# A change to a kernel

A Trainium2 kernel in raw Bass. Each change is traced through the code before it is run; then its result is given, and at the end why.

## The inputs

From the reference program:

~~~python
kernel_name = 'mk_macaron_d2_jaxref_r4_3aaf96'
~~~

The reference program's inputs, by name, type and shape:

~~~text
L0_attn_x: float32 [8, 512, 256]
L0_attn_Wq: float32 [256, 256]
L0_attn_Wk: float32 [256, 256]
L0_attn_Wv: float32 [512, 256]
L0_attn_Wg: float32 [512, 256]
L0_attn_Wgk1: float32 [32, 256]
L0_attn_Wgk2: float32 [256, 32]
L0_attn_bgk2: float32 [256]
L0_attn_Wout: float32 [256, 512]
L0_attn_rms_w: float32 [128]
L0_ffn_w12: float32 [8, 512, 256]
L0_ffn_w3: float32 [8, 256, 256]
L0_ffn_shared_w1: float32 [1024, 256]
L0_ffn_shared_w2: float32 [1024, 256]
L0_ffn_shared_w3: float32 [256, 1024]
L0_ffn_router_w: float32 [8, 256]
L0_ffn_expert_bias: float32 [8]
L1_attn_w_qkv: float32 [768, 256]
L1_attn_b_qkv: float32 [768]
L1_attn_w_out: float32 [256, 256]
L1_attn_b_out: float32 [256]
L1_ffn_W1: float32 [1024, 256]
L1_ffn_b1: float32 [1024]
L1_ffn_W2: float32 [256, 1024]
L1_ffn_b2: float32 [256]
~~~

## The kernel

This version passes the check below. Parts that the changes do not touch are left out, as marked.

~~~python
from contextlib import ExitStack
import concourse.bass as bass
from concourse import mybir
P = 128
D = 256
KT = D // P
NSEQ, SEQ = 8, 512
TPS = SEQ // P
EPS = 1e-5
WS = 64.0
HS = 16.0
NE, HE = 8, 256
HSH = 1024
SU, EU = HSH // P, HE // P
TOPK = 2
REGION = NSEQ * SEQ + P
TILES = NSEQ * SEQ * TOPK // P + NE - 1
TILES += -TILES % 4
DUMP = TILES - NSEQ * SEQ * TOPK // P
ROWS = NE * REGION + DUMP * P
FF = 1024
FU = FF // P
PRODS = 4
RELUS = 4
H, DK, DV = 4, 64, 128
GPAIR = H // 2
LOW = 32
GATE_NORM = 32.0
AH, AD = 16, 16
PAD = 16
QB, KB = 32, 64
NB = SEQ // QB
BPT = P // QB
HG = AH // 4
VF = NB // 2 + 1
VF_FIRST = 5
MASKED = -1e30
ALU = mybir.AluOpType
ACT = mybir.ActivationFunctionType
AX = mybir.AxisListType
# ... lines 41 to 43 left out
LATER = {"w_up": KT * NE * 2 * HE, "w_dn": NE * EU * D, "g_qk": KT * 2 * H * DK, "g_v": KT * H * DV,
         "g_g": KT * H * DV, "g_k1": KT * LOW, "g_k2": H * DK, "a_o": KT * D}
LPS = 2
LCH = sum(LATER.values()) // (NSEQ * LPS)
# ... lines 48 to 50 left out
SUBLAYERS = ("ffn0", "gla", "ffn0", "l1ffn", "win", "l1ffn")
CONST_COLS = {"ident": 128, "ones": 128, "causal": 128, "cumref": 128, "after": 128, "ends": 2, "tri": NE * NE,
              "window": 64, "edge": 2, "heads": 8, "iota": TILES, "regions": NE}
def const_at(name):
    at = 0
    for n, w in CONST_COLS.items():
        if n == name:
            return slice(at, at + w)
        at += w
NCONST = sum(CONST_COLS.values())
def ds(at, n):
    return bass.ds(at, n)
def build(nc, T, out):
    ctx = ExitStack()
    with ctx:
        def sb(name, shape, dt=F32):
            return ctx.enter_context(nc.sbuf_tensor(name, shape, dt))
        def sem(name):
            return ctx.enter_context(nc.semaphore(name))
# ... lines 70 to 73 left out
        def const(name):
            return consts[:, const_at(name)]
        ident = const("ident")
        def pair(name, cols, rows=P):
            return sb(name + "_hi", [rows, cols], F16), sb(name + "_lo", [rows, cols], F16)
# ... lines 79 to 85 left out
        def later_at(name, rows=P):
            at = 0
            for n, w in LATER.items():
                if n == name:
                    return later[0][0:rows, at:at + w], later[1][0:rows, at:at + w]
                at += w
# ... lines 92 to 114 left out
        XW = SEQ + 2 * PAD
        xt_hi = sb("xt_hi", [P, 2, KT, XW], F16)
        xt_lo = sb("xt_lo", [P, 2, KT, XW], F16)
        TOK = slice(PAD, PAD + SEQ)
        WORK = 44416
        work = sb("work", [P, WORK // 4])
        class Carve:
            def __init__(self, base=None):
                self.base = work if base is None else base
                self.room = (4 if base is None else 2) * self.base.shape[1]
                self.at = 0
# ... lines 126 to 141 left out
        ps = ctx.enter_context(nc.psum_tensor("ps", [P, 8, 512], F32))
# ... lines 143 to 146 left out
        NST = 4
# ... lines 148 to 160 left out
        def names(prefix, text):
            return {n: sem(f"{prefix}_{n}") for n in text.split()}
        S = []
        for n, kind in enumerate(SUBLAYERS):
            text = {
# ... lines 166 to 171 left out
                "gla": "t_ready t_hi t_lo qk_ready qk_copied logits_ready lb_ready soft_step g_ready v_ready v_copied "
                       "kt_ready cum_ready exps_ready q_ready k_ready kdec_ready at_ready masked st_ready s_step "
                       "gate_ready gate_done o_ready sq_ready ss_ready orstd_step orstd_ready og_ready ogt_ready "
                       "ogt_hi ogt_lo y_ready y_taken",
# ... lines 176 to 184 left out
        def earlier(n):
            return SUBLAYERS[:n].count("ffn0")
        SPLIT = [("w_sh1", wsh1, KT * HSH), ("w_sh2", wsh2, KT * HSH), ("w_r", wr, KT * NE), ("w_sh3", wsh3, SU * D),
                 ("g_o", go, H * D), ("a_qkv", aqkv, KT * 3 * D)]
        FIRST = 4
        CH = 2048
        TERN = [("w_1", w1q), ("w_2", w2q)]
# ... lines 192 to 194 left out
        def load_of(m):
            return m if m < FIRST else m + len(TERN)
        def load_done(eng, m):
            eng.wait_ge(staged[m % NST], 16 * (m // NST + 1))
        def staging_left(eng):
            eng.wait_ge(w_lo_done, len(SPLIT))
            eng.wait_ge(tern, 10)
        def ffn0_space():
# ... lines 203 to 210 left out
            m.silu, m.prod = r([2, SEQ]), r([PRODS, SEQ])
            m.scores, m.biased, m.mask, m.rank, m.row = (r([TPS, NE]) for _ in range(5))
            m.beats, m.ties = r([TPS, NE, NE]), r([TPS, NE, NE])
            m.onehot, m.picked = r([TOPK, TPS * NE]), r([TOPK, TPS * NE])
# ... lines 215 to 223 left out
        def later_stage(m):
            return yg[:, :, :].rearrange("p t d -> p (t d)")[:, 0:LCH], m.tile_x.rearrange("p v d -> p (v d)")[:, 0:LCH]
        def yg_buffers(n):
            if "ffn0" in SUBLAYERS[n:]:
                return [yg[:, :, :]]
            at = Carve(wup[0])
            return [at([TPS, D]), at([TPS, D])]
        def is_last(g):
            return isinstance(g, int) and g == NSEQ - 1
        def after_ffn0(n):
            return n > 0 and SUBLAYERS[n - 1] == "ffn0"
        def l1ffn_space():
            r = Carve()
            return r([2, FU, SEQ], F16), r([2, FU, SEQ], F16), r([RELUS, SEQ])
# ... lines 238 to 274 left out
        STORE_LAG = 6
        expert_x = nc.dram_tensor("expert_x", (ROWS, D + 1), F32, kind="Internal").ap()
        expert_y = nc.dram_tensor("expert_y", (TILES * P, D), F32, kind="Internal").ap()
        GB = (3, 4, 5, 6)
        QKB = (0, 1, 2, 7)
        SB = (2, 7, 0, 1)
        block = ctx.enter_context(nc.Block())
        def each_sequence(eng, body, peel=False):
            with eng.Fori(0, NSEQ // 2 - peel) as i:
                for u in range(2):
                    body(2 * i + u, u)
            if peel:
                for u in range(2):
                    body(NSEQ - 2 + u, u)
        def each_tile(eng, step, depth):
            def has_of(i):
                return lambda back: 0 <= i - back < TILES
            first = 8
            for i in range(first):
                step(i, i // 4, i % 4, has_of(i))
            with eng.Fori(first // 4, TILES // 4) as b:
                for u in range(4):
                    step(4 * b + u, b, u, lambda back: True)
            for i in range(TILES, TILES + depth):
                step(i, i // 4, i % 4, has_of(i))
        def skewed(eng, step):
            step(0, 0, True, False)
            with eng.Fori(0, NSEQ // 2 - 1) as i:
                step(2 * i + 1, 1, True, True)
                step(2 * i + 2, 0, True, True)
            step(NSEQ - 1, 1, True, True)
            step(NSEQ, 0, False, True)
# ... lines 307 to 340 left out
                def step(i, b, u, has):
                    if has(0):
                        row = sp.value_load(m.table[0:1, ds(i, 1)], min_val=0, max_val=ROWS - P)
                        if not isinstance(i, int) or i >= 4:
                            sp.wait_ge(s["tile_prod"], i - 3 + T0)
                        sp.dma_start(m.tile_x[:, u, :], expert_x[ds(row, P), :]).then_inc(s[f"tile_in{u}"], 16)
                    if has(STORE_LAG):
                        j, v = i - STORE_LAG, (u - STORE_LAG) % 4
                        sp.wait_ge(s["tile_y"], j + 1 + T0)
                        sp.dma_start(expert_y[ds(j * P, P), :], m.t_y[:, v, :]).then_inc(s[f"tile_out{v}"], 16)
# ... lines 351 to 365 left out
            def rstd_of(m):
                pool.wait_ge(mv_ready, m + 1)
                nc.gpsimd.tensor_tensor(rstd[:], mv[:, :, 1], eps[:], ALU.add).then_inc(rstd_step, 1)
                pool.wait_ge(rstd_step, m + 3)
                nc.gpsimd.tensor_tensor(rstd[:], rstd[:], neghalf[:, 0:TPS], ALU.pow).then_inc(rstd_ready, 1)
            def work_left(n):
                if n:
                    pool.wait_ge(x_updated, N0(n))
                else:
                    staging_left(pool)
# ... lines 376 to 390 left out
            def gathers(n):
                for v in range(4):
                    pool.wait_ge(S[n - 1][f"tile_out{v}"], 4 * TILES * (1 + earlier(n - 1)))
                gather(n - 1, 0, 0, yg_buffers(n))
                rstd_of(N0(n))
                gather(n - 1, 1, 1, yg_buffers(n))
            def more_gathers(n, g, u):
                if after_ffn0(n) and not (isinstance(g, int) and g >= NSEQ - 2):
                    gather(n - 1, g + 2, u, yg_buffers(n))
            def l1ffn(n):
                s = S[n]
                def body(g, u):
                    pool.wait_ge(xn_ready, g + N0(n) + 1)
                    for t in range(TPS):
                        ins = nc.gpsimd.tensor_tensor(x[:, ds(g * TPS + t, 1), :], x[:, ds(g * TPS + t, 1), :],
                                                      b2_row[:, None, :], ALU.add)
                    ins.then_inc(s["bias_added"], 1)
                    rstd_of(g + N0(n) + 1)
                    more_gathers(n, g, u)
                each_sequence(pool, body, after_ffn0(n))
# ... lines 411 to 432 left out
            def gla(n):
                s, m = S[n], gla_space()
                work_left(n)
                nc.gpsimd.memset(m.qz, 0.0).then_inc(s["q_ready"], 2)
                def body(g, u):
                    rstd_of(g + N0(n) + 1)
                    more_gathers(n, g, u)
                    pool.wait_ge(s["ss_ready"], g * TPS + TPS)
                    nc.gpsimd.tensor_tensor(m.orstd, m.ss, eps[:, None, :].broadcast_to([P, TPS, H]), ALU.add).then_inc(s["orstd_step"], 1)
                    pool.wait_ge(s["orstd_step"], g + 1)
                    nc.gpsimd.tensor_tensor(m.orstd, m.orstd, neghalf.rearrange("p (a b) -> p a b", b=H), ALU.pow).then_inc(s["orstd_ready"], 1)
                each_sequence(pool, body, after_ffn0(n))
# ... lines 445 to 483 left out
            def halves_hi(which):
                for m in which:
                    name, dst, n = SPLIT[m]
                    load_done(act, load_of(m))
                    nc.scalar.activation(dst[0][:, 0:n], stage[:, load_of(m) % NST, 0:n], ACT.Copy,
                                         scale=rms_col if name == "g_o" else WS).then_inc(w_hi_done, 1)
            def later_hi(m, g, v):
                act.wait_ge(later_in[v], 16 * (g + 1))
                nc.scalar.activation(later[0][:, ds((g * LPS + v) * LCH, LCH)], later_stage(m)[v], ACT.Copy,
                                     scale=WS).then_inc(later_hi_done, 1)
            def xt_hi_of(m, u):
                act.wait_ge(pt_ready, m + 1)
                nc.scalar.activation(xt_hi[:, u, :, TOK], ps[:, 0:KT, :], ACT.Copy).then_inc(xt_hi_ready, 1)
# ... lines 497 to 500 left out
                    def hi(k):
                        act.wait_ge(s["prod_ready"], (g + G0) * SU + k + 3)
                        if k == 0:
                            act.wait_ge(s["y_ready"], (g + G0) * 2 + 2)
                        nc.scalar.activation(m.h_hi[:, k, :], m.prod[:, k % PRODS, :], ACT.Copy).then_inc(s["h_hi_ready"], 1)
# ... lines 506 to 548 left out
                    def hi(k):
                        act.wait_ge(s["relu_ready"], g * FU + k + 1)
                        if k == 0:
                            act.wait_ge(s["y_ready"], g * 2 + 2)
                        nc.scalar.activation(h_hi[:, u, k, :], relu[:, k % RELUS, :], ACT.Copy).then_inc(s["h_hi_ready"], 1)
# ... lines 554 to 567 left out
                def low_queries_keys(g, first=False):
                    act.wait_ge(s["t_ready"], g + 1)
                    nc.scalar.activation(m.t_hi[0:LOW], ps[0:LOW, 2, :], ACT.Copy, scale=1 / WS).then_inc(s["t_hi"], 1)
                    for j in range(2 * GPAIR):
                        act.wait_ge(s["qk_ready"], g * 2 * GPAIR + j + 1)
                        if j == GPAIR and not first:
                            act.wait_ge(s["ss_ready"], g * TPS)
                        dst, p = (m.q, j) if j < GPAIR else (m.k, j - GPAIR)
                        nc.scalar.activation(dst[:, p], ps[:, QKB[j], :], ACT.Copy,
                                             scale=(DK ** -0.5 if j < GPAIR else 1.0) / WS).then_inc(s["qk_copied"], 1)
# ... lines 578 to 613 left out
                def queries_keys(g):
                    for j in range(2 * KT):
                        act.wait_ge(s["qk_ready"], g * 2 * KT + j + 1)
                        f = j % KT
                        dst, b = (m.q[:, f], bq_col) if j < KT else (m.k[:, f, TOK], bk_col)
                        nc.scalar.activation(dst, ps[:, 2 + j, :], ACT.Identity, bias=b[:, f:f + 1],
                                             scale=1 / WS).then_inc(s["qk_copied"], 1)
# ... lines 621 to 638 left out
                def ct_hi(s, m, g, t):
                    act.wait_ge(s["ct_ready"], g * TPS + t + 3)
                    nc.scalar.activation(m.c_hi[:, :, t * P:(t + 1) * P], ps[:, 1, 0:KT * P].rearrange("p (f q) -> p f q", f=KT),
                                         ACT.Copy).then_inc(s["ct_hi"], 1)
# ... lines 643 to 655 left out
        def _(dve):
            def halves_lo(which):
                for m in which:
                    name, dst, n = SPLIT[m]
                    dve.wait_ge(w_hi_done, m + 1)
                    nc.vector.scalar_tensor_tensor(out=dst[1][:, 0:n], in0=stage[:, load_of(m) % NST, 0:n],
                                                   scalar=rms_col if name == "g_o" else WS, in1=dst[0][:, 0:n],
                                                   op0=ALU.mult, op1=ALU.subtract).then_inc(w_lo_done, 1)
            def later_lo(m, g, v):
                at = ds((g * LPS + v) * LCH, LCH)
                dve.wait_ge(later_hi_done, g * LPS + v + 1)
                nc.vector.scalar_tensor_tensor(out=later[1][:, at], in0=later_stage(m)[v], scalar=WS, in1=later[0][:, at],
                                               op0=ALU.mult, op1=ALU.subtract).then_inc(later_lo_done, 1)
# ... lines 669 to 686 left out
            def ln_stats(m, at):
                for t in range(TPS):
                    ins = nc.vector.bn_stats(stats[:, t, :], x[:, ds(at + t, 1), :].rearrange("p a d -> p (a d)"))
                ins.then_inc(ln_step, 1)
                dve.wait_ge(ln_step, m + 1)
                dve.sem_inc(stood, 1)
                for t in range(TPS):
                    ins = nc.vector.bn_aggr(mv[:, t, :], stats[:, t, :])
                ins.then_inc(mv_ready, 1)
            def ln_scale(m, at, first=False):
                dve.wait_ge(mv_ready, m + 1)
                dve.wait_ge(rstd_ready, m + 1)
                if not first:
                    dve.wait_ge(pt_ready, m)
                for t in range(TPS):
                    ins = nc.vector.tensor_scalar(xn[:, t, 0:D], x[:, ds(at + t, 1), :].rearrange("p a d -> p (a d)"),
                                                  mv[:, t, 0:1], rstd[:, t:t + 1], ALU.subtract, ALU.mult)
                ins.then_inc(xn_ready, 1)
            def xt_lo_of(m, u):
                dve.wait_ge(xt_hi_ready, m + 1)
                nc.vector.tensor_tensor(xt_lo[:, u, :, TOK], ps[:, 0:KT, :], xt_hi[:, u, :, TOK], ALU.subtract).then_inc(xt_lo_ready, 1)
            def next_at(g):
                return ((g + 1) % NSEQ) * TPS
            def integer_rows(n, q, u):
                nc.vector.tensor_scalar(gather_rows[:, u], expert_rows[:, :, ds(q * TPS, TPS)], 0.0, None,
                                        ALU.add).then_inc(S[n]["rows_step"], 1)
            def combine(n, q, u):
                s, G0 = S[n], earlier(n) * NSEQ
                dve.wait_ge(s["gathered0"], 16 * TPS * (q + 1 + G0))
                dve.wait_ge(s["gathered1"], 16 * TPS * (q + 1 + G0))
                integer_rows(n, q + 2, u)
                b = yg_buffers(n + 1)
                xs = x[:, ds(q * TPS, TPS), :]
                nc.vector.tensor_tensor(xs, xs, b[u % len(b)], ALU.add).then_inc(s["combined"], 1)
                dve.wait_ge(s["combined"], q + 1 + G0)
                dve.sem_inc(stood, 1)
            def next_stats(n, g, u):
                if after_ffn0(n) and not is_last(g):
                    combine(n - 1, g + 1, 1 - u)
                ln_stats(g + N0(n) + 1, next_at(g))
            def ffn0(n):
# ... lines 728 to 731 left out
                GSTEPS, TAB_STEPS = 13, 20
# ... lines 733 to 742 left out
                def body(g, u):
                    step = [0]
                    def link(ins):
                        step[0] += 1
                        ins.then_inc(s["gate_step"], 1)
                        dve.wait_ge(s["gate_step"], (g + G0) * GSTEPS + step[0])
                    def choose():
# ... lines 750 to 757 left out
                        link(nc.vector.tensor_reduce(m.rank, m.beats, AX.X, ALU.add))
                        nc.vector.tensor_scalar(m.mask, m.rank, float(TOPK), None, ALU.is_lt).then_inc(s["mask_ready"], 1)
                        for r in range(TOPK):
                            ins = nc.vector.tensor_scalar(m.onehot[:, r], m.rank.rearrange("p t e -> p (t e)"), float(r), None,
# ... lines 762 to 782 left out
                    def lo(k):
                        dve.wait_ge(s["h_hi_ready"], (g + G0) * SU + k + 1)
                        nc.vector.tensor_tensor(m.h_lo[:, k, :], m.prod[:, k % PRODS, :], m.h_hi[:, k, :],
                                                ALU.subtract).then_inc(s["h_lo_ready"], 1)
                    def take(half):
                        dve.wait_ge(s["y_ready"], (g + G0) * 2 + half + 3)
                        xs = x[:, ds(g * TPS + 2 * half, 2), :]
                        nc.vector.scalar_tensor_tensor(out=xs, in0=ps[:, 6 + half, :].rearrange("p (t d) -> p t d", t=2),
                                                       scalar=0.5 / (WS * HS), in1=xs, op0=ALU.mult,
                                                       op1=ALU.add).then_inc(s["y_taken"], 1)
# ... lines 793 to 822 left out
                    def link(ins):
                        done[0] += 1
                        ins.then_inc(s["tab_step"], 1)
                        dve.wait_ge(s["tab_step"], done[0] + earlier(n) * TAB_STEPS)
# ... lines 827 to 886 left out
                        if not isinstance(j, int) or j >= 4:
                            dve.wait_ge(s[f"tile_out{v}"], 16 * (b - (1 if u < 3 else 0)) + 4 * T0)
                        nc.vector.tensor_scalar(m.t_y[:, v], ps[:, 6 + v % 2, 0:D], 0.5 / (WS * HS), None,
                                                ALU.mult).then_inc(s["tile_y"], 1)
                each_tile(dve, step, 3)
                dve.wait_ge(s["tile_y"], TILES + T0)
                dve.sem_inc(x_updated, NSEQ)
                combine(n, 0, 0)
                ln_stats(N0(n + 1), 0)
                ln_scale(N0(n + 1), 0)
                xt_lo_of(N0(n + 1), 0)
            def l1ffn(n):
                s = S[n]
                h_hi, h_lo, relu = l1ffn_space()
                dve.sem_inc(s["h_lo_ready"], RELUS)
                dve.sem_inc(s["y_taken"], 2)
                def step(g, u, up, down):
                    if up:
                        up_part(g, u)
                    if down:
                        down_part(g - 1, u, up)
                    else:
                        xt_lo_of(g + N0(n) + 1, 1 - u)
                def up_part(g, u):
                    for k in range(FU):
                        dve.wait_ge(s["h_hi_ready"], g * FU + k + 1)
                        nc.vector.tensor_tensor(h_lo[:, u, k, :], relu[:, k % RELUS, :], h_hi[:, u, k, :],
                                                ALU.subtract).then_inc(s["h_lo_ready"], 1)
                        if k == 0:
                            next_stats(n, g, u)
                        if k == 4:
                            ln_scale(g + N0(n) + 1, next_at(g))
                def down_part(g, u, next_one):
                    for half in range(2):
                        if half and next_one:
                            xt_lo_of(g + N0(n) + 2, 1 - u)
                        dve.wait_ge(s["y_ready"], g * 2 + half + 5)
                        dve.wait_ge(s["bias_added"], g + 1)
                        xs = x[:, ds(g * TPS + 2 * half, 2), :]
                        nc.vector.scalar_tensor_tensor(out=xs, in0=ps[:, 6 + half, :].rearrange("p (t d) -> p t d", t=2),
                                                       scalar=0.5, in1=xs, op0=ALU.mult, op1=ALU.add).then_inc(s["y_taken"], 1)
                    dve.wait_ge(s["y_taken"], g * 2 + 4)
                    dve.sem_inc(x_updated, 1)
                skewed(dve, step)
            def gla(n):
                s, m = S[n], gla_space()
                dve.sem_inc(s["y_taken"], 2)
                def low(g):
                    dve.wait_ge(s["t_hi"], g + 1)
                    nc.vector.scalar_tensor_tensor(out=m.t_lo[0:LOW], in0=ps[0:LOW, 2, :], scalar=1 / WS, in1=m.t_hi[0:LOW],
                                                   op0=ALU.mult, op1=ALU.subtract).then_inc(s["t_lo"], 1)
                def body(g, u):
                    step = [0]
                    def link(ins):
                        step[0] += 1
                        ins.then_inc(s["s_step"], 1)
                        dve.wait_ge(s["s_step"], g * (1 + 2 * TPS) + step[0])
                    for j, b in enumerate((2, 7)):
                        dve.wait_ge(s["logits_ready"], g * 2 + j + 1)
                        nc.vector.scalar_tensor_tensor(
                            out=m.lb[:, 2 * j:2 * j + 2], in0=ps[:, b, :].rearrange("p (t d) -> p t d", t=2), scalar=1 / WS,
                            in1=bgk_row[:, None, :].broadcast_to([P, 2, H * DK]), op0=ALU.mult, op1=ALU.add).then_inc(s["lb_ready"], 1)
                    next_stats(n, g, u)
                    dve.wait_ge(s["soft_step"], g * 3 + 3)
                    nc.vector.scalar_tensor_tensor(out=m.lb, in0=m.lb, scalar=0.0, in1=m.soft, op0=ALU.min,
                                                   op1=ALU.subtract).then_inc(s["g_ready"], 1)
                    ln_scale(g + N0(n) + 1, next_at(g))
                    dve.wait_ge(s["exps_ready"], g * 4 + 2)
                    for j, b in enumerate((2, 7)):
                        dve.wait_ge(s["kt_ready"], g * 2 + j + 1)
                        sl = m.soft[:, 2 * j:2 * j + 2]
                        nc.vector.scalar_tensor_tensor(out=sl, in0=ps[:, b, :].rearrange("p (t d) -> p t d", t=2), scalar=1 / WS,
                                                       in1=sl, op0=ALU.mult, op1=ALU.mult).then_inc(s["kdec_ready"], 1)
                    xt_lo_of(g + N0(n) + 1, 1 - u)
                    dve.wait_ge(s["exps_ready"], g * 4 + 3)
                    for h in range(2):
                        sl = slice(h * DK, (h + 1) * DK)
                        nc.vector.tensor_tensor(m.qz[sl, :, h], m.q[sl], m.up[sl], ALU.mult).then_inc(s["q_ready"], 1)
                    dve.wait_ge(s["exps_ready"], g * 4 + 4)
                    nc.vector.tensor_tensor(m.k, m.k, m.down, ALU.mult).then_inc(s["k_ready"], 1)
                    dve.wait_ge(s["q_ready"], g * 2 + 4)
                    link(nc.vector.memset(m.s, 0.0))
                    for c in range(TPS):
                        for p in range(GPAIR):
                            ins = nc.vector.tensor_scalar(m.states[:, c, p], m.s[:, p], m.ends[:, p, c, 0:1], None, ALU.mult)
                        link(ins)
                        dve.wait_ge(s["st_ready"], g * TPS + c + 1)
                        for p in range(GPAIR):
                            for h in range(2):
                                sl = slice(h * DK, (h + 1) * DK)
                                at = (2 * p + h) * DV
                                ins = nc.vector.scalar_tensor_tensor(
                                    out=m.s[sl, p], in0=m.s[sl, p], scalar=m.ends[sl, p, c, 1:2],
                                    in1=ps[sl, SB[c], at:at + DV], op0=ALU.mult, op1=ALU.add)
                        link(ins)
                        dve.wait_ge(s["at_ready"], g * TPS + c + 1)
                        nc.vector.tensor_tensor(m.att[:, c].rearrange("p (h t) -> p h t", h=H), ps[:, GB[c], :].rearrange("p (h t) -> p h t", h=H),
                                                const("causal")[:, None, :].broadcast_to([P, H, P]), ALU.mult).then_inc(s["masked"], 1)
                    for c in range(TPS):
                        dve.wait_ge(s["sq_ready"], g * TPS + c + 1)
                        nc.vector.tensor_reduce(m.ss[:, c], m.squares[:, c % 2].rearrange("p (h e) -> p h e", h=H), AX.X,
                                                ALU.add).then_inc(s["ss_ready"], 1)
                    if not is_last(g):
                        low(g + 1)
                    dve.wait_ge(s["orstd_ready"], g + 1)
                    dve.wait_ge(s["gate_done"], g * TPS + TPS)
                    for c in range(TPS):
                        for h in range(H):
                            sl = slice(h * DV, (h + 1) * DV)
                            ins = nc.vector.scalar_tensor_tensor(out=m.gate[:, c, sl], in0=ps[:, GB[c], sl],
                                                                 scalar=m.orstd[:, c, h:h + 1], in1=m.gate[:, c, sl],
                                                                 op0=ALU.mult, op1=ALU.mult)
                        ins.then_inc(s["og_ready"], 1)
                    for c in range(TPS):
                        dve.wait_ge(s["ogt_hi"], g * TPS + c + 1)
                        nc.vector.tensor_tensor(m.o_lo[:, c].rearrange("p h t -> p (h t)"), ps[:, SB[c], :],
                                                m.o_hi[:, c].rearrange("p h t -> p (h t)"), ALU.subtract).then_inc(s["ogt_lo"], 1)
                    for half in range(2):
                        dve.wait_ge(s["y_ready"], g * 2 + half + 1)
                        xs = x[:, ds(g * TPS + 2 * half, 2), :]
                        nc.vector.scalar_tensor_tensor(out=xs, in0=ps[:, 3 + half, :].rearrange("p (t d) -> p t d", t=2),
                                                       scalar=1 / WS, in1=xs, op0=ALU.mult, op1=ALU.add).then_inc(s["y_taken"], 1)
                    dve.wait_ge(s["y_taken"], g * 2 + 4)
                    dve.sem_inc(x_updated, 1)
                low(0)
                each_sequence(dve, body, True)
            def win(n):
                s, m = S[n], win_space()
                dve.wait_ge(s["zeroed"], 1)
                dve.sem_inc(s["y_taken"], 2)
                def body(g, u):
                    def softmax(t):
                        i = t % 2
                        sc = ps[:, 2:4, :].rearrange("p a (b k) -> p (a b) k", k=KB)
                        dve.wait_ge(s["sc_ready"], g * TPS + t + 3)
                        nc.vector.tensor_reduce(m.mx, sc, AX.X, ALU.max).then_inc(s["mx_ready"], 1)
                        dve.wait_ge(s["mx_ready"], g * TPS + t + 1)
                        nc.vector.tensor_tensor(m.p[:, i], sc, m.mx[:, :, None].broadcast_to([P, BPT * KT * 2, KB]),
                                                ALU.subtract).then_inc(s["sub_ready"], 1)
                    def sums(t):
                        dve.wait_ge(s["exp_ready"], g * TPS + t + 1)
                        nc.vector.tensor_reduce(m.sum, m.p[:, t % 2], AX.X, ALU.add).then_inc(s["sum_ready"], 1)
                        dve.wait_ge(s["sum_ready"], g * TPS + t + 1)
                        nc.vector.reciprocal(m.rl, m.sum).then_inc(s["rl_ready"], 1)
                    def normalize(t):
                        dve.wait_ge(s["c_ready"], g * TPS + t + 1)
                        dve.wait_ge(s["rl_ready"], g * TPS + t + 1)
                        dve.wait_ge(s["ct_ready"], g * TPS + t + 1)
                        for b in range(BPT):
                            to = slice(b * QB, (b + 1) * QB)
                            for h in range(4):
                                sl = slice(h * QB, (h + 1) * QB)
                                own = slice(h * AD, (h + 1) * AD)
                                c = ps[sl, 6 + b // 2, b % 2 * D:(b % 2 + 1) * D].rearrange("p (a k) -> p a k", k=4 * AD)
                                ins = nc.vector.tensor_tensor(
                                    m.ctx[to, t % 2].rearrange("p (a k) -> p a k", k=4 * AD)[:, :, own], c[:, :, own],
                                    m.rl[sl, 4 * b:4 * b + 4, None].broadcast_to([QB, 4, AD]), ALU.mult)
                        ins.then_inc(s["cn_ready"], 1)
                    def ct_lo(t):
                        dve.wait_ge(s["ct_hi"], g * TPS + t + 1)
                        sl = slice(t * P, (t + 1) * P)
                        nc.vector.tensor_tensor(m.c_lo[:, :, sl], ps[:, 1, 0:KT * P].rearrange("p (f q) -> p f q", f=KT),
                                                m.c_hi[:, :, sl], ALU.subtract).then_inc(s["ct_lo"], 1)
                    ln_stats(g + N0(n) + 1, next_at(g))
                    for j in range(VF):
                        if j == VF_FIRST:
                            softmax(0)
                        dve.wait_ge(s["v_ready"], g * VF + j + 1)
                        for h in range(2):
                            w = 2 * (j - 1 + h)
                            if not 0 <= w < NB:
                                continue
                            sl = slice(h * KB, (h + 1) * KB)
                            ins = nc.vector.scalar_tensor_tensor(
                                out=m.vz[sl, w:w + 2].rearrange("p w f d -> p (w f) d")[:, :, sl],
                                in0=ps[sl, 4 + j % 4, :].rearrange("p (w d) -> p w d", d=P)[:, :, sl], scalar=1 / WS,
                                in1=bv_row[sl].rearrange("p (w d) -> p w d", d=P)[:, :, sl], op0=ALU.mult, op1=ALU.add)
                        ins.then_inc(s["v_copied"], 1)
                    dve.wait_ge(s["v_copied"], g * (VF + 2) + VF)
                    for e, w in enumerate((0, NB - 1)):
                        nc.vector.tensor_scalar(m.vz[:, w], m.vz[:, w], const("edge")[:, e:e + 1], None,
# ... lines 1068 to 1103 left out
        def _(pe):
            def mm3(out_, a, b, start, stop):
                nc.tensor.matmul(out_, a[0], b[0], start=start, stop=False)
                nc.tensor.matmul(out_, a[0], b[1], start=False, stop=False)
                return nc.tensor.matmul(out_, a[1], b[0], start=False, stop=stop)
            def both(w, sl):
                return w[0][:, sl], w[1][:, sl]
            def xt(u, k, sl=slice(0, SEQ)):
                sl = slice(PAD + sl.start, PAD + sl.stop)
                return xt_hi[:, u, k, sl], xt_lo[:, u, k, sl]
            def transposes(m):
                pe.wait_ge(xn_ready, m + 1)
                for k in range(KT):
                    for t in range(TPS):
                        ins = nc.tensor.transpose(ps[:, k, t * P:(t + 1) * P], xn[:, t, k * P:(k + 1) * P], ident)
                ins.then_inc(pt_ready, 1)
            def xt_ready(m):
                pe.wait_ge(xt_hi_ready, m + 1)
                pe.wait_ge(xt_lo_ready, m + 1)
            def ffn0(n):
# ... lines 1124 to 1128 left out
                def router(g, u):
                    xt_ready(g + N0(n))
                    for t in range(TPS):
                        for k in range(KT):
                            ins = mm3(ps[:, 0, t * NE:(t + 1) * NE], xt(u, k, slice(t * P, (t + 1) * P)),
                                      both(wr, slice(k * NE, (k + 1) * NE)), k == 0, k == KT - 1)
                    ins.then_inc(s["router_ready"], 1)
                def positions(g):
                    pe.wait_ge(s["mask_ready"], (g + G0) + 1)
                    pos, total = ps[:, 0, 64:64 + TPS * NE], ps[:, 0, 96:96 + NE]
                    nc.tensor.matmul(pos, const("causal"), m.mask.rearrange("p t e -> p (t e)"), start=True, stop=False,
                                     skip_group_check=True)
                    for t in range(TPS - 1):
                        nc.tensor.matmul(pos[:, (t + 1) * NE:].rearrange("p (t e) -> p t e", e=NE), const("ones"),
                                         m.mask[:, t:t + 1].broadcast_to([P, TPS - 1 - t, NE]), start=False, stop=(t == TPS - 2),
                                         skip_group_check=True)
                    for t in range(TPS):
                        ins = nc.tensor.matmul(total, const("ones"), m.mask[:, t], start=(t == 0), stop=(t == TPS - 1),
                                               skip_group_check=True)
                    ins.then_inc(s["pos_ready"], 1)
                def body(g, u):
                    def up(q):
                        b = 2 + 2 * (q % 2)
                        pe.wait_ge(s["prod_ready"], (g + G0) * SU + q + 1)
                        for half in range(2):
                            for k in range(KT):
                                w = both((wsh1, wsh2)[half], slice(k * HSH + q * P, k * HSH + (q + 1) * P))
                                ins = mm3(ps[:, b + half, :], w, xt(u, k), k == 0, k == KT - 1)
                        ins.then_inc(s["up_ready"], 1)
                    def down(half):
                        pe.wait_ge(s["y_taken"], (g + G0) * 2 + half + 1)
                        for t in range(2 * half, 2 * half + 2):
                            sl = slice(t * P, (t + 1) * P)
                            for q in range(SU):
                                if t == 0 and q >= SU - 2:
                                    pe.wait_ge(s["h_hi_ready"], (g + G0) * SU + q + 1)
                                    pe.wait_ge(s["h_lo_ready"], (g + G0) * SU + q + 1 + PRODS)
                                ins = mm3(ps[:, 6 + half, (t % 2) * D:(t % 2 + 1) * D], (h[0][:, q, sl], h[1][:, q, sl]),
                                          both(wsh3, slice(q * D, (q + 1) * D)), q == 0, q == SU - 1)
                        ins.then_inc(s["y_ready"], 1)
# ... lines 1169 to 1189 left out
                def columns(u, back):
                    return pe.snap((now if u >= back else past)[(u - back) % 4], min_val=0, max_val=(NE - 1) * 2 * HE)
# ... lines 1192 to 1239 left out
                def step(g, u, up, down):
                    if up:
                        up_part(g, u)
                    if down:
                        down_part(g - 1, 1 - u, up)
                    else:
                        transposes(g + N0(n) + 1)
                def up_part(g, u):
                    xt_ready(g + N0(n))
                    for q in range(FU):
                        if q >= 4 or not isinstance(g, int) or g:
                            pe.wait_ge(s["relu_ready"], g * FU + q - 3)
                        for k in range(KT):
                            w = w1q[:, k * FF + q * P:k * FF + (q + 1) * P]
                            nc.tensor.matmul(ps[:, 2 + q % 4, :], w, xt_hi[:, u, k, TOK], start=(k == 0), stop=False)
                            ins = nc.tensor.matmul(ps[:, 2 + q % 4, :], w, xt_lo[:, u, k, TOK], start=False, stop=(k == KT - 1))
                        ins.then_inc(s["up_ready"], 1)
# ... lines 1257 to 1260 left out
                        if half and next_one:
                            transposes(g + N0(n) + 2)
                        pe.wait_ge(s["y_taken"], g * 2 + half + 1)
                        for t in range(2 * half, 2 * half + 2):
                            sl = slice(t * P, (t + 1) * P)
                            for q in range(FU):
                                o = ps[:, 6 + half, (t % 2) * D:(t % 2 + 1) * D]
                                w = w2q[:, q * D:(q + 1) * D]
                                nc.tensor.matmul(o, h_hi[:, u, q, sl], w, start=(q == 0), stop=False)
                                ins = nc.tensor.matmul(o, h_lo[:, u, q, sl], w, start=False, stop=(q == FU - 1))
                        ins.then_inc(s["y_ready"], 1)
                skewed(pe, step)
            def gla(n):
                s, m = S[n], gla_space()
                def project(u, out_, w, c, n_, transposed=None):
                    for k in range(KT):
                        wk = both(w, slice(k * (w[0].shape[1] // KT) + c, k * (w[0].shape[1] // KT) + c + n_))
                        if transposed is None:
                            ins = mm3(out_, wk, xt(u, k), k == 0, k == KT - 1)
                        else:
                            ins = mm3(out_, xt(u, k, slice(transposed * P, (transposed + 1) * P)), wk, k == 0, k == KT - 1)
                    return ins
                def low_queries_keys(g, u):
                    xt_ready(g + N0(n))
                    project(u, ps[0:LOW, 2, :], gk1, 0, LOW).then_inc(s["t_ready"], 1)
                    for j in range(2 * GPAIR):
                        if j == GPAIR:
                            pe.wait_ge(s["t_hi"], g + 1)
                            pe.wait_ge(s["t_lo"], g + 1)
                        project(u, ps[:, QKB[j], :], gqk, j * P, P).then_inc(s["qk_ready"], 1)
                def body(g, u):
                    pe.wait_ge(s["qk_copied"], (g + 1) * 2 * GPAIR)
                    for j, b in enumerate((2, 7)):
                        for t in range(2):
                            sl = slice((2 * j + t) * P, (2 * j + t + 1) * P)
                            ins = mm3(ps[:, b, t * H * DK:(t + 1) * H * DK], (m.t_hi[0:LOW, sl], m.t_lo[0:LOW, sl]),
                                      (gk2[0][:, :], gk2[1][:, :]), True, True)
                        ins.then_inc(s["logits_ready"], 1)
                    for c in range(TPS):
                        if c < 2:
                            pe.wait_ge(s["y_taken"], g * 2 + c + 1)
                        project(u, ps[:, GB[c], :], gv, 0, H * DV, c).then_inc(s["v_ready"], 1)
                    for j, b in enumerate((2, 7)):
                        pe.wait_ge(s["lb_ready"], g * 2 + j + 1)
                        for t in range(2):
                            ins = project(u, ps[:, b, t * H * DK:(t + 1) * H * DK], gqk, H * DK, H * DK, 2 * j + t)
                        ins.then_inc(s["kt_ready"], 1)
                    pe.wait_ge(s["g_ready"], g + 1)
                    pe.wait_ge(s["v_copied"], g * TPS + TPS)
                    for p in range(GPAIR):
                        for c in range(TPS):
                            gp = m.lb[:, c, p * P:(p + 1) * P]
                            nc.tensor.matmul(ps[:, 3 + p, c * P:(c + 1) * P], gp, const("cumref"), start=True, stop=True)
                            at = (p * TPS + c) * 2
                            nc.tensor.matmul(ps[:, 0, at:at + 2], gp, const("ends"), start=True, stop=True)
                    for c in range(TPS):
                        ins = nc.tensor.matmul(ps[:, 5 + c // 2, (c % 2) * 256:(c % 2 + 1) * 256], const("after"), m.lb[:, c],
                                               start=True, stop=True)
                    ins.then_inc(s["cum_ready"], 1)
                    pe.wait_ge(s["exps_ready"], g * 4 + 1)
                    transposes(g + N0(n) + 1)
                    pe.wait_ge(s["kdec_ready"], g * 2 + 2)
                    for c in range(TPS):
                        if c == 2:
                            xt_ready(g + N0(n) + 1)
                        for p in range(GPAIR):
                            ins = nc.tensor.matmul(ps[:, SB[c], p * 256:(p + 1) * 256], m.soft[:, c, p * P:(p + 1) * P],
                                                   m.v[:, c, p * 256:(p + 1) * 256], start=True, stop=True)
                        ins.then_inc(s["st_ready"], 1)
                    pe.wait_ge(s["q_ready"], g * 2 + 4)
                    pe.wait_ge(s["k_ready"], g + 1)
                    for c in range(TPS):
                        sl = slice(c * P, (c + 1) * P)
                        for p in range(GPAIR):
                            ins = nc.tensor.matmul(ps[:, GB[c], p * 256:(p + 1) * 256], m.k[:, p, sl], m.qz[:, p, :, sl],
                                                   start=True, stop=True)
                        ins.then_inc(s["at_ready"], 1)
                    for c in range(TPS):
                        pe.wait_ge(s["masked"], g * TPS + c + 1)
                        project(u, ps[:, GB[c], :], gg, 0, H * DV, c).then_inc(s["gate_ready"], 1)
                    for c in range(TPS):
                        pe.wait_ge(s["gate_done"], g * TPS + c + 1)
                        for h in range(H):
                            o = ps[:, GB[c], h * DV:(h + 1) * DV]
                            nc.tensor.matmul(o, m.att[:, c, h * P:(h + 1) * P], m.v[:, c, h * DV:(h + 1) * DV],
                                             start=True, stop=False)
                            ins = nc.tensor.matmul(o, m.qz[:, h // 2, h % 2, c * P:(c + 1) * P], m.states[:, c, h // 2],
                                                   start=False, stop=True)
                        ins.then_inc(s["o_ready"], 1)
                    if not is_last(g):
                        low_queries_keys(g + 1, 1 - u)
                        pe.wait_ge(s["qk_copied"], (g + 2) * 2 * GPAIR)
                    for c in range(TPS):
                        pe.wait_ge(s["og_ready"], g * TPS + c + 1)
                        for h in range(H):
                            ins = nc.tensor.transpose(ps[:, SB[c], h * P:(h + 1) * P], m.gate[:, c, h * DV:(h + 1) * DV], ident)
                        ins.then_inc(s["ogt_ready"], 1)
                    for half in range(2):
                        pe.wait_ge(s["ogt_hi"], g * TPS + 2 * half + 2)
                        pe.wait_ge(s["ogt_lo"], g * TPS + 2 * half + 2)
                        for t in range(2):
                            c = 2 * half + t
                            for h in range(H):
                                ins = mm3(ps[:, 3 + half, t * D:(t + 1) * D], (m.o_hi[:, c, h], m.o_lo[:, c, h]),
                                          both(go, slice(h * D, (h + 1) * D)), h == 0, h == H - 1)
                        ins.then_inc(s["y_ready"], 1)
                low_queries_keys(0, 0)
                each_sequence(pe, body, True)
            def win(n):
                s, m = S[n], win_space()
                pe.sem_inc(s["sc_ready"], 2)
                pe.sem_inc(s["ct_ready"], 2)
                pe.wait_ge(s["zeroed"], 1)
                def queries_keys(g, u):
                    xt_ready(g + N0(n))
                    for j in range(2 * KT):
                        for k in range(KT):
                            c = k * 3 * D + j * P
                            ins = mm3(ps[:, 2 + j, :], both(aqkv, slice(c, c + P)), xt(u, k), k == 0, k == KT - 1)
                        ins.then_inc(s["qk_ready"], 1)
                def body(g, u):
                    def scores(t):
                        pe.wait_ge(s["qz_ready"], g * TPS + t + 1)
                        for b in range(2):
                            nc.tensor.matmul(ps[:, 2 + b, :], ident16[:], window16[:], start=True, stop=False, skip_group_check=True)
                            for w in range(2):
                                for f in range(KT):
                                    for hg in range(2):
                                        blk = 2 * b + w
                                        at = ((w * KT + f) * 2 + hg) * KB
                                        key = (t * BPT + blk) * QB
                                        ins = nc.tensor.matmul(
                                            ps[:, 2 + b, at:at + KB], m.qz[:, t % 2 * KT + f, blk, 4 * hg:4 * hg + 4].rearrange("p h q -> p (h q)"),
                                            m.k[:, f, key:key + KB], start=False, stop=True, skip_group_check=True)
                        ins.then_inc(s["sc_ready"], 1)
                    def turn(t):
                        pe.wait_ge(s["exp_ready"], g * TPS + t + 1)
                        if t == 0:
                            pe.wait_ge(s["v_copied"], g * (VF + 2) + VF + 2)
                        for j in range(BPT * KT):
                            ins = nc.tensor.transpose(ps[:, 4 + j // 4, (j % 4) * P:(j % 4 + 1) * P],
                                                      m.p[:, t % 2, 2 * j:2 * j + 2].rearrange("p a b -> p (a b)"), ident)
                        ins.then_inc(s["pt_ready"], 1)
                    def values(t):
                        pe.wait_ge(s["pt_copied"], g * TPS + t + 1)
                        if t >= 1:
                            pe.wait_ge(s["cn_ready"], g * TPS + t)
                        for j in range(BPT * KT):
                            w = m.pt[:, t % 2, j]
                            ins = nc.tensor.matmul(ps[:, 6 + j // 4, (j % 4) * P:(j % 4 + 1) * P], w,
                                                   m.vz[:, t * BPT + j // KT, j % KT], start=True, stop=True)
                        ins.then_inc(s["c_ready"], 1)
                    def context(t):
                        pe.wait_ge(s["cn_ready"], g * TPS + t + 1)
                        if t >= 1:
                            pe.wait_ge(s["ct_lo"], g * TPS + t)
                        for f in range(KT):
                            ins = nc.tensor.transpose(ps[:, 1, f * P:(f + 1) * P], m.ctx[:, t % 2, f * P:(f + 1) * P], ident)
                        ins.then_inc(s["ct_ready"], 1)
                    for j in range(VF):
                        if j == VF_FIRST:
                            pe.wait_ge(s["qk_copied"], g * 2 * KT + 2 * KT)
                            scores(0)
                        if j in (2, 3):
                            pe.wait_ge(s["y_taken"], g * 2 + j - 1)
                        if j < 2:
                            pe.wait_ge(s["qk_copied"], g * 2 * KT + KT + j + 1)
                        if j >= 4:
                            pe.wait_ge(s["v_copied"], g * (VF + 2) + j - 3)
                        for w in range(2):
                            at = (2 * j + w) * QB
                            lhs, half = slice(at - 2 * QB, at - 2 * QB + P), slice(0, P)
# ... lines 1433 to 1501 left out
    def tiles(w):
        k, n = w.shape
        return np.ascontiguousarray(w.reshape(k // P, P, n).transpose(1, 0, 2).reshape(P, -1))
    def down(v):
        return v.reshape(-1, P).T
# ... lines 1507 to 1531 left out
def kernel(**inputs):
    import numpy as np
    import concourse.bacc as bacc
    from concourse.bass_utils import run_bass_kernel_spmd
    nc = bacc.Bacc("TRN2", target_bir_lowering=False, num_devices=1)
    arrays = laid_out(np, {k: np.asarray(v) for k, v in inputs.items()})
    T = {n: nc.dram_tensor(f"in_{n}", v.shape, mybir.dt.from_np(v.dtype), kind="ExternalInput").ap()
         for n, v in arrays.items()}
    out = nc.dram_tensor("out_x", (NSEQ * SEQ, D), F32, kind="ExternalOutput").ap()
    build(nc, T, out)
    r = run_bass_kernel_spmd(nc, [{f"in_{n}": v for n, v in arrays.items()}], core_ids=[0])
    return r.results[0]["out_x"].reshape(NSEQ, SEQ, D)
~~~

## The check

Each version is built for the chip and then run in the instruction-level simulator with its race detector on. The run must end, and the outputs must be finite and agree with the reference within bounds. A version can fail by a data race, a semaphore race, a deadlock, NaN or inf, wrong values, a read of memory that it has not written, or a refusal by the build. The simulator fills memory that was never written with NaN and refuses most reads of bytes that still belong to an earlier tile.

## Change 1, to the kernel above

~~~diff
--- before.py
+++ after.py
@@ -966,7 +966,7 @@
                     nc.vector.tensor_tensor(m.k, m.k, m.down, ALU.mult).then_inc(s["k_ready"], 1)
                     dve.wait_ge(s["q_ready"], g * 2 + 4)
                     link(nc.vector.memset(m.s, 0.0))
-                    for c in range(TPS):
+                    def state(c):
                         for p in range(GPAIR):
                             ins = nc.vector.tensor_scalar(m.states[:, c, p], m.s[:, p], m.ends[:, p, c, 0:1], None, ALU.mult)
                         link(ins)
@@ -979,9 +979,18 @@
                                     out=m.s[sl, p], in0=m.s[sl, p], scalar=m.ends[sl, p, c, 1:2],
                                     in1=ps[sl, SB[c], at:at + DV], op0=ALU.mult, op1=ALU.add)
                         link(ins)
+                    def mask(c):
                         dve.wait_ge(s["at_ready"], g * TPS + c + 1)
                         nc.vector.tensor_tensor(m.att[:, c].rearrange("p (h t) -> p h t", h=H), ps[:, GB[c], :].rearrange("p (h t) -> p h t", h=H),
                                                 const("causal")[:, None, :].broadcast_to([P, H, P]), ALU.mult).then_inc(s["masked"], 1)
+                    state(0)
+                    state(1)
+                    mask(0)
+                    mask(1)
+                    state(2)
+                    mask(2)
+                    mask(3)
+                    state(3)
                     for c in range(TPS):
                         dve.wait_ge(s["sq_ready"], g * TPS + c + 1)
                         nc.vector.tensor_reduce(m.ss[:, c], m.squares[:, c % 2].rearrange("p (h e) -> p h e", h=H), AX.X,
@@ -1340,6 +1349,7 @@
                         project(u, ps[:, GB[c], :], gg, 0, H * DV, c).then_inc(s["gate_ready"], 1)
                     for c in range(TPS):
                         pe.wait_ge(s["gate_done"], g * TPS + c + 1)
+                        pe.wait_ge(s["s_step"], g * (1 + 2 * TPS) + 2 + 2 * c)
                         for h in range(H):
                             o = ps[:, GB[c], h * DV:(h + 1) * DV]
                             nc.tensor.matmul(o, m.att[:, c, h * P:(h + 1) * P], m.v[:, c, h * DV:(h + 1) * DV],
~~~

### Trace

1. Hunks in order.
 - Hunk 1 (DVE, `gla`): the loop over `c` becomes `def state(c)`, covering `m.states`, `m.s`, `m.ends`, PSUM banks `SB[c]` = 2, 7, 0, 1, and `s_step`, `st_ready`.
 - Hunk 2 (DVE): `mask(c)` covers banks `GB[c]` = 3, 4, 5, 6, `m.att`, `at_ready`, `masked`. The call order is state 0, state 1, mask 0, mask 1, state 2, mask 2, mask 3, state 3.
 - Hunk 3 (PE): adds `pe.wait_ge(s["s_step"], g * (1 + 2 * TPS) + 2 + 2 * c)` before the output matmuls.

2. Do the `s_step` counts still fit? Within a sequence, `link(memset)` is 1. `state(c)` links at 2+2c (states written) and 3+2c (`m.s` updated). For c = 0: 2, 3; c = 1: 4, 5; c = 2: 6, 7; c = 3: 8, 9. The total is 9 = `1 + 2 * TPS`. For g = 3 the base is 27, and `state(3)` gives 35 and 36. The states keep their order, so the recurrence in `m.s` is unchanged, and only DVE increments `s_step`, each time followed by its own wait. No other increment can meet the PE wait.

3. Does PE read `m.states[:, c, h // 2]` after its write? The new wait asks for 2, 4, 6, 8 above the base, exactly the link after the two `tensor_scalar` writes of `m.states[:, c]`. In the old order `masked` covered this. For c = 3 `masked` no longer does, but 8 does. This read is closed by the new line.

4. Can the new order deadlock? PE issues all four `st_ready` groups first, with `xt_ready(g + N0(n) + 1)` at c = 2. DVE's share, `xt_lo_of`, is already issued before `q_ready`. PE then issues all four `at_ready` groups with no DVE wait among them beyond `q_ready` and `k_ready`, both set before `state(0)`. DVE's waits in states and masks therefore all find their increments. PE's wait for 8 needs only DVE to get past `mask(3)`, which needs `at_ready` of 4. No cycle appears here.

5. `m.att` and the GB banks: `mask(c)` reads `GB[c]` after `at_ready` and PE overwrites it with the gate projection only after `pe.wait_ge(s["masked"], g * TPS + c + 1)`. Masks remain in order 0 to 3, so each count names the right bank.

6. Which PE work later overwrites the SB banks that the states read? After the output matmuls comes `low_queries_keys(g + 1, 1 - u)`. It writes `ps[0:LOW, 2, :]`, then `QKB` = (0, 1, 2, 7). Bank 2 is read by `state(0)`, bank 7 by `state(1)`, and bank 0 by `state(2)`. All three come before `mask(2)`, each behind a link wait, so PE's earlier wait for `masked` of 4 orders them.

7. Bank 1 is read by `state(3)`: `in1=ps[sl, SB[c], at:at + DV]`, the four instructions between `s_step` 8 and 9. Previously they preceded `mask(3)`, and the link to 9 finished them before `masked` reached 4. Now they follow `mask(3)`. Does some other wait hold PE before `QKB[1]` = 1?

8. Following PE for g = 0: `masked` 4, gate projections, `gate_done` 4, `s_step` 8, matmuls for c = 3, `xt_ready` (already met), project to bank 2, project to bank 0, project to bank 1 at j = 1. The waits for `t_hi` and `t_lo` stand under `if j == GPAIR`, that is j = 2. `t_lo` would imply DVE had passed 9, since `low(g + 1)` comes after `state(3)`, but it comes after the bank 1 write. `s_step` 8 is met before the bank 1 reads start. No printed wait asks for 9.

9. Does ACT give an indirect order? `gate_done` follows `gate_ready`, which follows `masked`. The ACT body that signals it is in left-out lines and is not guessed at. Middle trip g = 3 has the same gap with 35 against 36; g = 7 skips `low_queries_keys` by `is_last`.

10. The PE projections in between make an actual overlap unlikely, yet distance is no order. The Trainium skill's PSUM page says a TensorE write and a VectorE read of one bank and quadrant must be kept apart by semaphores, because the hardware does not arbitrate.

11. Weighing: counts, states and masks hold. The one fault is the unordered pair on PSUM bank 1, DVE's last state update against PE's next-sequence query projection, present in seven of eight sequences. The forecast is that the race detector reports this pair.

Verdict before the run: it fails with a data race (chance of passing: 8 in 100).

### Result

The version failed with a data race.

~~~text
PsumBankConflict: PSUM bank conflict (core 0): PE WRITE(ps) and the earlier DVE READ(ps) both use PSUM bank 1, partitions 0-31, and nothing orders them: the earlier instruction is DVE instruction #799 and engine PE is only synchronized with DVE instructions through #796.
Prior Instruction I-4970 : DVE TensorScalarPtr out=[dt.float32@work_set+10896:[[11104, 64], [1, 128]]] in=[dt.float32@work_set+10896:[[11104, 64], [1, 128]], dt.float32@work_set+10767:[[11104, 64], [1, 1]], dt.float32@ps_set+768:[[4096, 64], [1, 128]]] op0=AluOpType.mult reverse0=False op1=AluOpType.add reverse1=False apply_transpose=False is_tensor_scalar_addr=False is_scalar_tensor_tensor=True is_tensor_tensor_scan=False negate_second_output=False 
Current Instruction I-9692 :  PE Matmult out=[dt.float32@ps_set+512:[[4096, 128], [1, 512]]] in=[dt.float16@xt_hi_set+1104:[[2176, 128], [1, 512]], dt.float16@later_hi_set+12416:[[16192, 128], [1, 128]]] start_tensor_calc=True stop_tensor_calc=False tile_size=(128, 128) tile_position=(0, 0) 
~~~

## Trying a fix

Steps 7 and 8 found it: DVE #799 is `state(3)`'s `p = 1, h = 0` read (`ps_set+768`); I-9692 is the `j = 1` projection at `ps_set+512`; #796 ends `s_step` 8. PE needs count 9 before `low_queries_keys`, which leaves the output matmuls waiting only for 8.

~~~diff
--- before.py
+++ after.py
@@ -1359,4 +1359,5 @@
                         ins.then_inc(s["o_ready"], 1)
                     if not is_last(g):
+                        pe.wait_ge(s["s_step"], (g + 1) * (1 + 2 * TPS))
                         low_queries_keys(g + 1, 1 - u)
                         pe.wait_ge(s["qk_copied"], (g + 2) * 2 * GPAIR)
~~~

Count 9 above the base is the last link of `state(3)`, so all its bank 1 reads finish before the next projections begin. DVE reaches it using `st_ready` and `at_ready` increments PE has already issued, so no cycle arises. For g = 7 the skipped projections leave bank 1 to the transposes, which wait for `og_ready`, after that link. The remaining risk is an overlap in left-out ACT lines or the carved space. Chance of passing: 90 in 100.

The patched version passed the check.

The run confirms that the added wait, with the change's order kept, satisfies the check; the patched version was not run on a chip. The wait cures the fault. It stands before the whole of `low_queries_keys(g + 1, 1 - u)`, so it also gives up the overlap of the last state update with the projections to banks 2 and 0, which the bank 1 fault alone does not require. No other printed place needs mending.

## Why change 1 failed

The Trainium skill's PSUM page gives the rule: engines that use one bank and quadrant need a semaphore between them, since the hardware does not arbitrate and a collision can return wrong data. Before the change, `mask(3)`'s work followed the last `link(ins)`, so `masked` covered the bank 1 reads as well. A chip is exposed whenever the two accesses overlap; how often they do was not measured. In the printed lines the `m.s` that `state(3)` leaves is not read again before the next sequence sets it to zero, so what is at stake here is the collision error rather than a wrong state.

The trace in hindsight. The forecast was right, and for the reported cause: steps 7 and 8 decided it, and both hold. The numbers recount: counts 35 and 36 at g = 3, and seven sequences that reach `low_queries_keys`. Step 9 left open whether the ACT code that signals `gate_done`, not printed, gives an indirect order; the message settles that it does not cover these reads. Step 10's view that an overlap is unlikely was a guess about timing and was not run. The patched version adds one wait and passes, which agrees with what steps 2 to 6 found on the counts, the masks and the deadlock question.

To carry over. When a loop body is split and its parts are reordered, list every access, in PSUM or SBUF, that an in-order signal such as `masked` used to cover, and check that some wait still orders each of them before the later access that conflicts with it, not only the write that the consumer needs.
